# A change to a kernel

A Trainium2 kernel in Tile. Each change is traced through the code before it is run; then its result is given, and at the end why.

## The inputs

From the reference program:

~~~python
kernel_name = 'mk_flamingo_gated_d2_seqx_r2_a54e1a'
~~~

The reference program's inputs, by name, type and shape:

~~~text
x: float32 [8, 224, 512]
ctx_1024: float32 [8, 750, 512]
mask_BxSxS2_bf1: bool [8, 224, 750]
g_xattn: float32 [2]
g_ffn: float32 [2]
L0_xattn_Wq: float32 [512, 512]
L0_xattn_Wk: float32 [512, 512]
L0_xattn_Wv: float32 [512, 512]
L0_xattn_Wo: float32 [512, 512]
L0_ffn_w1: float32 [2048, 512]
L0_ffn_conv_w: float32 [2048, 1, 3]
L0_ffn_conv_b: float32 [2048]
L0_ffn_w2: float32 [512, 2048]
L1_xattn_Wq: float32 [512, 512]
L1_xattn_Wkv: float32 [512, 1024]
L1_xattn_Wo: float32 [512, 512]
L1_ffn_w_gate: float32 [1408, 512]
L1_ffn_w_up: float32 [1408, 512]
L1_ffn_w_down: float32 [512, 1408]
~~~

## The kernel

This version passes the check below. Parts that the changes do not touch are left out, as marked.

~~~python
from contextlib import ExitStack
import concourse.bass as bass
import concourse.tile as tile
from concourse import mybir
from concourse.masks import make_identity
F32 = mybir.dt.float32
BF16 = mybir.dt.bfloat16
U8 = mybir.dt.uint8
I32 = mybir.dt.int32
AF = mybir.ActivationFunctionType
ALU = mybir.AluOpType
AX = mybir.AxisListType
B, S, D = 8, 224, 512
M = 750
TP = 112
TF = 128
NF = B * S // TF
NT = S // TP
KC = D // 128
MH = M // 2
CP = 125
NKT = M // CP
HID0 = 2048
NC0 = HID0 // 128
HID1 = 1408
NC1 = HID1 // 128
CW = 352
QW = 704
BLK = 16
EPS = 1e-5
ROUND = 12582912.0
EXPONENT = 0x7F800000
STEP = 1.5 * 2.0**22
DOWN = 1.0 - 2.0**-23
MASKED = 3.0e38
class Net:
    def __init__(self, ctx, tc, t, out):
        self.ctx, self.tc, self.nc, self.t, self.out = ctx, tc, tc.nc, t, out
        self.flip = 0
    def pool(self, stack, name, bufs=1, side=None, space=None):
        kw = {}
        if side is not None:
            kw["side"] = side
        if space is not None:
            kw["space"] = space
        return stack.enter_context(self.tc.tile_pool(name=name, bufs=bufs, **kw))
    def ps(self, tag, shape, dtype=F32):
        pool, bufs = (self.psum, {"m": 2, "t": 1}[tag]) if tag in "mt" else self.core[tag]
        return pool.tile(shape, dtype, tag=tag, name=f"ps_{tag}", bufs=bufs)
    def psum_pool(self, stack, **tags):
        pool = self.pool(stack, "core", space=bass.MemoryType.PSUM)
        self.core = {tag: (pool, bufs) for tag, bufs in tags.items()}
    def evac(self, dst, src):
        self.flip ^= 1
        if self.flip:
            self.nc.scalar.copy(dst, src)
        else:
            self.nc.vector.tensor_copy(dst, src)
    def setup(self):
        nc, t = self.nc, self.t
        c = self.pool(self.ctx, "const", side="left")
        self.small = self.pool(self.ctx, "small", bufs=4, side="left")
        self.psum = self.pool(self.ctx, "psum", space=bass.MemoryType.PSUM)
        self.ident = c.tile([128, 128], F32, name="ident")
        make_identity(nc, self.ident)
        self.ident16 = c.tile([128, 128], BF16, name="ident16")
        nc.vector.tensor_copy(self.ident16, self.ident)
        self.pick = [c.tile([128, KC, CP], BF16, name=f"pick{n}") for n in range(2)]
        self.spread_r = c.tile([128, KC, 128], BF16, name="spread")
        for g in range(KC):
            for heads, pick in zip((16, 8), self.pick):
                one = c.tile([128, 1], F32, name="one", bufs=2)
                rows = self.ident.rearrange("p (h r) -> p h r", h=heads // KC)
                nc.vector.tensor_reduce(one, rows[:, :, 3 * g : 3 * g + 3], AX.XY, ALU.add)
                nc.vector.tensor_copy(pick[:, g, :], one.to_broadcast([128, CP]))
            own = c.tile([128, 2], F32, name="own", bufs=2)
            rows = self.ident.rearrange("p (h r) -> p h r", h=2)
            nc.vector.tensor_reduce(own, rows[:, :, 12 + 3 * g : 15 + 3 * g], AX.X, ALU.add)
            nc.vector.tensor_copy(
                self.spread_r[:, g, :].rearrange("p (h r) -> p h r", h=2),
                own.unsqueeze(2).to_broadcast([128, 2, 64]),
            )
        self.stat = [
            [c.tile([TP, NT, 128], BF16, name=f"stat{layer}_{n}") for n in range(2)]
# ... lines 85 to 88 left out
        self.ones = c.tile([128, 128], F32, name="ones")
        nc.gpsimd.memset(self.ones, 1.0)
        self.neghalf = c.tile([128, NT], F32, name="neghalf")
        nc.gpsimd.memset(self.neghalf, -0.5)
        graw = c.tile([128, 4], F32, name="graw")
        nc.sync.dma_start(out=graw, in_=t["gates"])
        self.gate = c.tile([128, 4], F32, name="gate")
        nc.scalar.activation(self.gate, graw, AF.Tanh)
        self.cw = c.tile([128, NC0, 3], F32, name="cw")
        self.cb = c.tile([128, NC0], F32, name="cb")
# ... lines 99 to 101 left out
        self.mid = [dram.tile([S, D], F32, name=f"mid{b}") for b in range(B)]
        self.last = dram.tile([B * S, D], F32, name="last")
        self.wd = dram.tile([128, NC1, D], F32, name="wd_quantized")
        self.xp = self.pool(self.ctx, "x", side="left")
    def load_x(self, src):
        x = self.xp.tile([TP, NT, D], F32, name="x", bufs=3)
        self.nc.sync.dma_start(out=x, in_=src.rearrange("(t p) d -> p t d", p=TP))
        return x
    def store_x(self, dst, x):
        self.nc.sync.dma_start(out=dst.rearrange("(t p) d -> p t d", p=TP), in_=x)
    def norm_stats(self, x):
        nc = self.nc
        mv = self.small.tile([TP, NT, 2], F32, name="mv")
        for i in range(NT):
            st = self.small.tile([TP, 6], F32, name="st")
            nc.vector.bn_stats(st, x[:, i, :])
            nc.vector.bn_aggr(mv[:, i, :], st)
        ve = self.small.tile([TP, NT], F32, name="ve")
        nc.vector.tensor_scalar(ve, mv[:, :, 1], EPS, None, ALU.add)
        rstd = self.small.tile([TP, NT], F32, name="rstd")
        nc.gpsimd.tensor_tensor(rstd, ve, self.neghalf[:TP], ALU.pow)
        return mv, rstd
    def normed(self, pool, x, i, mv, rstd):
        xn = pool.tile([TP, D], F32, name="xn")
        self.nc.vector.tensor_scalar(
            xn, x[:, i, :], mv[:, i, 0:1], rstd[:, i : i + 1], ALU.subtract, ALU.mult
        )
        return xn
    def transposed(self, dst, src, i):
        nc = self.nc
        half = src.dtype == BF16
        pt = self.ps("t", [128, KC, TP], BF16 if half else F32)
        ident = self.ident16 if half else self.ident
        for k in range(KC):
            nc.tensor.transpose(pt[:, k, :], src[:, k * 128 : (k + 1) * 128], ident[:TP, :TP])
        nc.scalar.copy(dst[:, :, i * TP : (i + 1) * TP], pt)
    def diagonals(self, cols):
        diags = []
        for col in cols:
            diags.append(self.small.tile([TP, TP], F32, name="diag", bufs=2))
            self.nc.vector.tensor_scalar(diags[-1], self.ident[:TP, :TP], col, None, ALU.mult)
        return diags
    def spread(self, dst, diags):
        nc = self.nc
        pb = self.ps("t", [128, S])
        for i, diag in enumerate(diags):
            nc.tensor.matmul(
                pb[:, i * TP : (i + 1) * TP], lhsT=self.ones[:TP, :], rhs=diag, start=True, stop=True
            )
        nc.scalar.copy(dst, pb)
    def pin(self):
        last = {}
        for ins in list(self.nc.cur_bb.bb.instructions):
            if ins.engine not in (
                mybir.EngineType.PE,
                mybir.EngineType.DVE,
                mybir.EngineType.Activation,
            ):
                continue
            if ins.engine in last:
                self.tc.add_manual_dep(
                    ins,
                    last[ins.engine].name,
                    mybir.DependencyInfo(
                        mybir.DependencyClass.NoSync, mybir.DependencyReason.DATA
                    ),
                    reason="traced order",
                )
            last[ins.engine] = ins
    def piece(self, queues):
# ... lines 172 to 182 left out
        return None
    def fill(self, us, *queues):
        while self.owed < us and self.piece(queues) is not None:
            pass
        self.owed = max(self.owed - us, 0)
    def pace(self, us, *queues):
        while self.behind < us and self.piece(queues) is not None:
            if self.apart:
                break
    def finish(self, queue):
        while self.piece([queue]) is not None:
            pass
        self.owed = 0
    def weight(self, name, ap):
        w = self.wpool.tile([128, KC, D], F32, name=name)
        self.nc.sync.dma_start(out=w, in_=ap.rearrange("(k p) e -> p k e", p=128))
        self.w[name] = w
    def load_ctx(self, n, c):
        ctx_b = self.t["ctx"][n % B].rearrange("(k p) m -> p k m", p=128)
        cx = self.att.tile([128, KC, MH], F32, name="cx", bufs=2)
        self.nc.sync.dma_start(out=cx, in_=ctx_b[:, :, c * MH : (c + 1) * MH])
        self.jobs.setdefault(n, {"b": n % B, "cx": []})["cx"].append(cx)
    def load_rest(self, n):
        b, job = n % B, self.jobs[n]
        job["x"] = self.load_x(self.t["x"][b] if n < B else self.mid[b])
        if n >= B:
            job["raw"] = self.load_masks(b)
    def keys(self, n, c, g):
        nc, job = self.nc, self.jobs[n]
        if "kT" not in job:
            job["kT"] = [
                self.att.tile([128, M], F32, name="kT", bufs=2 * KC) for _ in range(KC)
# ... lines 215 to 228 left out
    def queries(self, n):
        nc, pool, job = self.nc, self.att, self.jobs[n]
# ... lines 231 to 233 left out
        xnT = pool.tile([128, KC, S], F32, name="xnT")
# ... lines 235 to 239 left out
        qT = job["qT"] = pool.tile([128, KC, S], F32, name="qT", bufs=2)
        for g0 in range(0, KC, 2):
# ... lines 242 to 255 left out
    def keys_queries(self, n):
        q = self.queries(n)
        for c in range(2):
            for g in range(KC):
                yield from self.keys(n, c, g)
                if (c, g) in ((0, 0), (0, 1), (0, 3), (1, 0), (1, 1)):
                    yield next(q)
                if (c, g) == (1, 2):
                    yield from q
    def values(self, n):
        nc, job = self.nc, self.jobs[n]
        v = job["v"] = []
        for j in range(NKT):
            v.append(self.att.tile([CP, D], F32, name="v", bufs=NKT))
            c, at = divmod(j * CP, MH)
            pv = self.ps("m", [CP, D])
            for k in range(KC):
                nc.tensor.matmul(
                    pv,
                    lhsT=job["cx"][c][:, k, at : at + CP],
                    rhs=self.w["wv"][:, k, :],
                    start=k == 0,
                    stop=k == KC - 1,
                )
                if k < KC - 1:
                    yield 0.86, 0
            self.copy(v[j], pv)
            if n + 1 < 2 * B:
                if j % (NKT // 2) == NKT // 2 - 1:
                    self.load_ctx(n + 1, c)
                if j == NKT // 2 - 1:
                    self.load_rest(n + 1)
            yield 0.86, 0
    def project_out(self, n):
        nc, job = self.nc, self.jobs[n]
        x, aT = job["x"], job["aT"]
        for i in range(NT):
            po = self.ps("m", [TP, D])
            for g in range(KC):
                nc.tensor.matmul(
                    po,
                    lhsT=aT[:, g, i * TP : (i + 1) * TP],
                    rhs=self.w["wo"][:, g, :],
                    start=g == 0,
                    stop=g == KC - 1,
                )
                if g < KC - 1:
                    yield 0.86, 0
            xi = x[:, i, :]
            gcol = n // B
            nc.vector.scalar_tensor_tensor(
                xi, po, self.gate[:TP, gcol : gcol + 1], xi, ALU.mult, ALU.add
            )
            yield 0.86, 0.9
        if n >= B:
            b = job["b"]
            self.store_x(self.last[b * S : (b + 1) * S, :], x)
    def stat_rows(self, n, val):
        nc, pool = self.nc, self.att
        per, some = val.shape[2:]
        st = self.stat[n // B][n % 2]
        rows = st.rearrange("p t (h r) -> p t h r", h=per)[:, :, :, : 3 * some]
        rows = rows.rearrange("p t h (n c) -> p t h n c", c=3)
        left = val
        for part in range(3):
            piece = rows[:, :, :, :, part]
            nc.vector.tensor_copy(piece, left)
            if part < 2:
                rest = pool.tile([TP, NT, per, some], F32, name="rest", bufs=2)
# ... lines 325 to 327 left out
        def transposed():
            pt = self.ps("t", [128, NT, TP], BF16)
            for i in range(NT):
                nc.tensor.transpose(pt[:, i, :], st[:, i, :], self.ident16[:TP, :TP])
            sT = pool.tile([128, S], BF16, name="sT", bufs=2)
            nc.vector.tensor_copy(sT, pt.rearrange("p t q -> p (t q)"))
            return sT
        return transposed
    def weights_minus_max(self, heads, pick, sT, start):
        nc = self.nc
        for score, r, g, _, _ in heads:
            nc.tensor.matmul(
                score,
                lhsT=pick[r, g, :],
                rhs=sT[r, :].unsqueeze(1).to_broadcast([r.stop - r.start, 2, S]),
                start=start,
                stop=False,
            )
        for j in range(2):
            for score, r, _, q, k in heads:
                nc.tensor.matmul(
                    score[:, j * S : (j + 1) * S],
                    lhsT=k[r, j * CP : (j + 1) * CP],
                    rhs=q[r, :],
                    start=False,
                    stop=j == 1,
                )
    def attention16(self, n, early, late, beside):
        nc, pool, job = self.nc, self.att, self.jobs[n]
        kT, qT = job["kT"], job["qT"]
        rows = [slice(h * 32, (h + 1) * 32) for h in range(4)]
        part = pool.tile([TP, NT, KC, 4, 2], F32, name="part")
# ... lines 360 to 362 left out
                    sc = self.ps("quad", [TP, 4, 512])
# ... lines 364 to 380 left out
        val = pool.tile([TP, NT, KC, 4], F32, name="val")
# ... lines 382 to 391 left out
        sT = transposed()
        self.fill(0.7, late)
        self.behind = 0
        aT = job["aT"] = pool.tile([128, KC, S], F32, name="aT")
        for g in range(KC):
            pa = self.ps("pa", [128, 2, S])
            for j0 in range(0, NKT, 2):
                pw = self.ps("quad", [CP, 4, 512])
# ... lines 400 to 404 left out
                p = pool.tile([CP, 4, 2 * S], F32, name="p", bufs=2)
# ... lines 406 to 422 left out
            inv = pool.tile([128, 2, S], F32, name="inv")
# ... lines 424 to 427 left out
    def load_masks(self, b):
        nc, t = self.nc, self.t
        raws = []
        for i in range(NT):
            raws.append(self.att.tile([TP, M], U8, name="mraw", bufs=2))
            nc.sync.dma_start(out=raws[i], in_=t["mask"][b, i * TP : (i + 1) * TP, :])
        rawT = self.att.tile([CP, NKT, S], U8, name="mrawT")
        nc.sync.dma_start(out=rawT, in_=t["maskT"][b].rearrange("(j p) q -> p j q", p=CP))
        return raws, rawT
    def masks(self, raws, rawT):
        nc = self.nc
        masks = []
        for raw in raws:
            mb = self.att.tile([TP, 2, MH], BF16, name="mbias", bufs=2)
            nc.gpsimd.tensor_scalar(
                mb.rearrange("p c k -> p (c k)"), raw, -1.0, MASKED, ALU.add, ALU.mult
            )
            masks.append(mb)
        maskT = self.att.tile([CP, NKT, S], BF16, name="maskT")
        nc.gpsimd.tensor_scalar(maskT, rawT, -1.0, MASKED, ALU.add, ALU.mult)
        return masks, maskT
    def attention8(self, n, early, late, beside):
        self.copy = self.nc.vector.tensor_copy
        nc, pool, job = self.nc, self.att, self.jobs[n]
        kT, qT = job["kT"], job["qT"]
        rows = [slice(h * 64, (h + 1) * 64) for h in range(2)]
        masks, maskT = self.masks(*job["raw"])
        val = pool.tile([TP, NT, 2, 2, KC], F32, name="val8")
        total = pool.tile([TP, NT, 2, KC], F32, name="total")
        for g in range(KC):
            for i in range(NT):
                sc = self.ps("quad", [TP, 4, 512])
                for c in range(2):
                    for h, r in enumerate(rows):
                        nc.tensor.matmul(
                            sc[:, 2 * h + c, :MH],
                            lhsT=qT[r, g, i * TP : (i + 1) * TP],
                            rhs=kT[g][r, c * MH : (c + 1) * MH],
                            start=True,
                            stop=True,
                        )
                for h in range(2):
                    src = sc[:, 2 * h : 2 * h + 2, :MH]
                    mx = self.small.tile([TP, 1], F32, name="mx")
                    nc.vector.tensor_tensor_reduce(
                        out=src,
                        in0=src,
                        in1=masks[i],
                        scale=1.0,
                        scalar=-MASKED,
                        op0=ALU.add,
                        op1=ALU.max,
                        accum_out=mx,
                    )
                    nm = val[:, i, h, 0, g : g + 1]
                    nc.vector.tensor_scalar(nm, mx, -1.0e38, -1.0, ALU.max, ALU.mult)
                    nc.scalar.activation(
                        src, src, AF.Exp, bias=nm, accum_out=total[:, i, h, g : g + 1]
                    )
                self.fill(4.9, early, late)
                if g > 1 if n <= B + 1 else g < 2 and n == 2 * B - 1:
                    self.behind = 0
                    self.pace(0.1, beside)
        nc.vector.reciprocal(val[:, :, :, 1, :], total)
        transposed = self.stat_rows(n, val.rearrange("p t h w g -> p t h (w g)"))
        self.finish(early)
        self.copy = nc.scalar.copy
        self.fill(4.0, late)
        sT = transposed()
        self.fill(0.7, late)
        self.behind = -3.5 if n > B + 1 else 0
        aT = job["aT"] = pool.tile([128, KC, S], F32, name="aT")
        for g0 in range(0, KC, 2):
            heads = [(g, h, rows[h]) for g in (g0, g0 + 1) for h in range(2)]
            pi = self.ps("t", [128, 2, S])
            for g in range(g0, g0 + 2):
                nc.tensor.matmul(
                    pi[:, g - g0, :], lhsT=self.spread_r[:, g, :], rhs=sT, start=True, stop=True
                )
            inv = pool.tile([128, 2, S], F32, name="inv")
            nc.vector.tensor_copy(inv, pi)
            pa = self.ps("pa", [128, 2, S])
            for j0 in range(0, NKT, 2):
                pw = self.ps("quad", [CP, 4, 512])
                for at in range(4):
                    nc.tensor.matmul(
                        pw[:, at, : 2 * S],
                        lhsT=self.ident16[:CP, :CP],
                        rhs=maskT[:, j0 : j0 + 2, :],
                        start=True,
                        stop=False,
                    )
                self.weights_minus_max(
                    [
                        (pw[:, at, : 2 * S], r, g, qT[:, g, :], kT[g][:, j0 * CP : (j0 + 2) * CP])
                        for at, (g, h, r) in enumerate(heads)
                    ],
                    self.pick[1], sT, False,
                )
                p = pool.tile([CP, 4, 2 * S], F32, name="p", bufs=2)
                nc.scalar.activation(p, pw[:, :, : 2 * S], AF.Exp)
                if self.behind > 0:
                    self.behind = max(self.behind - 6.5, 0)
                if n < 2 * B - 1:
                    self.pace(3.0 if n == B else 1.0, beside)
                self.fill({B: 4.5, 2 * B - 1: 4.7}.get(n, 2.3), late)
                self.pace(6.0 if n == B else 1.0, beside)
                for j in (j0, j0 + 1):
                    for at, (g, h, r) in enumerate(heads):
                        col = g * 128 + h * 64
                        nc.tensor.matmul(
                            pa[r, g - g0, :],
                            lhsT=job["v"][j][:, col : col + 64],
                            rhs=p[:, at, (j - j0) * S : (j - j0 + 1) * S],
                            start=j == 0 and g == g0,
                            stop=j == NKT - 1 and g > g0,
                        )
            nc.vector.tensor_tensor(aT[:, g0 : g0 + 2, :], pa, inv, ALU.mult)
        self.finish(late)
    def ternary(self, stage, dst, src):
        nc = self.nc
        part = self.small.tile([128, 8], F32, name="part", bufs=2)
        pieces = []
        for i in range(8):
            pieces.append(stage.tile([128, HID0 // 2], F32, name="wst", bufs=8))
            nc.sync.dma_start(out=pieces[i], in_=src(i))
        for i in range(8):
            nc.vector.tensor_reduce(
                part[:, i : i + 1], pieces[i], AX.X, ALU.add, apply_absolute_value=True
            )
            yield 0, 1.2
        psum = self.ps("t", [128, 8])
        nc.tensor.matmul(psum, lhsT=self.ones, rhs=part, start=True, stop=True)
        tot = self.small.tile([128, 1], F32, name="wtot", bufs=2)
        nc.vector.tensor_reduce(tot, psum, AX.X, ALU.add)
        mean = stage.tile([128, 1], F32, name="wmean", bufs=2)
        nc.vector.tensor_scalar(mean, tot, 1.0 / (D * HID0), 1e-5, ALU.mult, ALU.max)
        inv = self.small.tile([128, 1], F32, name="winv", bufs=2)
        nc.vector.reciprocal(inv, mean)
        for i in range(8):
            ch = pieces[i]
            nc.vector.tensor_scalar(ch, ch, inv, 1.0, ALU.mult, ALU.min)
            nc.vector.tensor_scalar(ch, ch, -1.0, ROUND, ALU.max, ALU.add)
            nc.vector.tensor_scalar(dst(i), ch, ROUND, None, ALU.subtract)
            yield 0, 1.9
        return mean
    def ffn0_weights(self, pool, stage):
        t = self.t
        self.w1 = pool.tile([128, KC, HID0], BF16, name="w1")
        self.w2 = pool.tile([128, NC0, D], BF16, name="w2")
        w2 = self.w2.rearrange("p (i c) e -> p i (c e)", c=4)
        def piece(i):
            return i // 2, slice(i % 2 * (HID0 // 2), (i % 2 + 1) * (HID0 // 2))
        def at(m, i):
            r, cols = piece(i)
            return m[:, r, cols]
        def src(m, i):
            r, cols = piece(i)
            return t[m][r * 128 : (r + 1) * 128, cols]
# ... lines 587 to 589 left out
        self.worth1 = pool.tile([128, 1], F32, name="worth1")
        nc.vector.tensor_scalar(self.worth1, m1, 1.0 / 127.0, None, ALU.mult)
        self.worth2 = pool.tile([128, 1], F32, name="worth2")
# ... lines 593 to 595 left out
    def ffn0_setup(self, pool):
        self.hp = [pool.tile([128, 2, S + 2], F32, name=f"hp{i}") for i in range(2)]
        for h in self.hp:
            self.nc.gpsimd.memset(h, 0.0)
    def row_scales(self, most, least, worth):
        nc = self.nc
        mc = self.small.tile([TP, 1], F32, name="mc")
        nc.vector.tensor_scalar(mc, most, least, None, ALU.max)
        rc = self.small.tile([TP, 1], F32, name="rc")
        nc.vector.reciprocal(rc, mc)
        up = self.small.tile([TP, 1], F32, name="up")
        nc.vector.tensor_scalar(up, rc, 127.0, None, ALU.mult)
        down = self.small.tile([TP, 1], F32, name="down", bufs=6)
        nc.vector.tensor_tensor(down, mc, worth[:TP], ALU.mult)
        return up, down
    def ffn0(self, pool, n):
        nc, job = self.nc, self.jobs[n]
# ... lines 613 to 615 left out
        xqT = pool.tile([128, KC, S], BF16, name="xqT")
        downs, xqs = [], []
        for i in range(NT):
            xn = self.normed(pool, x, i, mv, rstd)
            most = self.small.tile([TP, 1], F32, name="most")
# ... lines 621 to 624 left out
            xqs.append(pool.tile([TP, D], BF16, name="xq", bufs=2))
# ... lines 626 to 632 left out
        bc = pool.tile([128, S], F32, name="bc")
# ... lines 634 to 636 left out
        hs = job["hs"] = pool.tile([128, NC0, S], F32, name="hs")
        mx = pool.tile([128, 2, S], F32, name="hmx")
        top = mx[:, 0, :]
        ys = {}
        def product(g):
# ... lines 642 to 654 left out
            y = ys[g] = pool.tile([128, 2, S], F32, name="y", bufs=3)
# ... lines 656 to 664 left out
        def taps(g):
            hp, y = self.hp[g % len(self.hp)], ys[g]
            for c in range(2):
                for tap, at in ((0, 0), (2, 2)):
                    nc.vector.scalar_tensor_tensor(
                        y[:, c, :],
                        hp[:, c, at : at + S],
                        self.cw[:, 2 * g + c, tap : tap + 1],
                        y[:, c, :],
                        ALU.mult,
                        ALU.add,
                    )
# ... lines 677 to 711 left out
        most = [self.small.tile([TP, 1], F32, name="most") for _ in range(NT)]
# ... lines 713 to 722 left out
        uc = pool.tile([128, S], F32, name="bc")
# ... lines 724 to 728 left out
        for c in range(0, NC0, 4):
# ... lines 730 to 733 left out
            nc.vector.tensor_scalar(
                hq[:, part, :S], hs[:, part, :], ROUND, -ROUND, ALU.add, ALU.add
            )
            yield 0, 1.7
    def ffn0_out(self, n, banks="t"):
        nc, job = self.nc, self.jobs[n]
        x, hq = job["x"], job["hq"]
        for i in range(NT):
            po = self.ps(banks[i % len(banks)], [TP, D])
            for c in range(NC0):
                nc.tensor.matmul(
                    po,
                    lhsT=hq[:, c, i * TP : (i + 1) * TP],
# ... lines 747 to 749 left out
                )
                if c % 4 == 3 and c < NC0 - 1:
                    yield 0.86, 0
            xi = x[:, i, :]
            nc.vector.scalar_tensor_tensor(xi, po, job["downs"][i], xi, ALU.mult, ALU.add)
            yield 0.86, 0.9
        self.store_x(self.mid[job["b"]], x)
    def fp4(self, pool, dst, src, n, bufs=1):
        nc = self.nc
        rows, nb = src.shape[0], n // BLK
        def new(name, width):
            most = D if n <= D else QW
            full = most * width // n
            return pool.tile([rows, full], F32, name=f"{name}{most}", bufs=bufs)[:, :width]
        def blocks(ap):
            return ap.rearrange("p (b k) -> p b k", k=BLK)
        def wide(ap):
            return ap.unsqueeze(2).to_broadcast([rows, nb, BLK])
        most, scale, inv = (new(f"q_{x}", nb) for x in ("most", "scale", "inv"))
        nc.vector.tensor_reduce(most, blocks(src), AX.X, ALU.max, apply_absolute_value=True)
        nc.vector.tensor_scalar(scale, most, 1.0 / 6.0, 1e-12, ALU.mult, ALU.max)
        nc.vector.reciprocal(inv, scale)
        a, e = new("q_a", n), new("q_e", n)
        nc.vector.scalar_tensor_tensor(
            blocks(a), blocks(src), DOWN, wide(inv), ALU.mult, ALU.mult
        )
        nc.vector.tensor_scalar(
            e.bitcast(I32), a.bitcast(I32), EXPONENT, None, ALU.bitwise_and
        )
        nc.vector.tensor_scalar(e, e, 1.0, STEP, ALU.max, ALU.mult)
        nc.vector.tensor_tensor(a, a, e, ALU.add)
        nc.vector.tensor_tensor(a, a, e, ALU.subtract)
        nc.gpsimd.tensor_tensor(blocks(dst), blocks(a), wide(scale), ALU.mult)
    def fp4_weights(self, work, puts):
        nc = self.nc
        pieces = [
            (put, src, r, c0, min(D, n_cols - c0))
            for put, src, n_rows, n_cols in puts
            for r in range(n_rows // 128)
            for c0 in range(0, n_cols, D)
        ]
        def load(n):
            _, src, r, c0, width = pieces[n]
            raw = work.tile([128, D], F32, name="wraw", bufs=2)[:, :width]
            nc.sync.dma_start(out=raw, in_=src[r * 128 : (r + 1) * 128, c0 : c0 + width])
            return raw
        def transposed(n, q):
            put, _, r, c0, width = pieces[n]
            nk = width // 128
            pt = self.ps("t", [128, nk, 128])
            for k in range(nk):
                nc.tensor.transpose(pt[:, k, :], q[:, k * 128 : (k + 1) * 128], self.ident)
            put(pt, c0 // 128, r)
        raw = load(0)
        for n in range(len(pieces)):
            ahead = load(n + 1) if n + 1 < len(pieces) else None
            q = work.tile([128, D], F32, name="wq4", bufs=2)[:, : pieces[n][-1]]
            self.fp4(work, q, raw, pieces[n][-1])
            yield 0, 4.0
            if n:
                transposed(n - 1, before)
                yield 0.45, 0
            raw, before = ahead, q
        transposed(len(pieces) - 1, q)
    def kept(self, dst):
        def put(pt, k, r):
            self.evac(dst[:, k : k + pt.shape[1], r * 128 : (r + 1) * 128], pt)
        return put
    def sent(self, work, dst):
        def put(pt, k, r):
            nk = pt.shape[1]
            some = work.tile([128, 4, 128], F32, name="wsome", bufs=2)
            self.evac(some[:, :nk, :], pt)
            self.nc.sync.dma_start(
                out=dst[:, k : k + nk, r * 128 : (r + 1) * 128], in_=some[:, :nk, :]
            )
        return put
    def ffn1_in(self, work, f, x, xn, xqT, bufs):
        nc = self.nc
        nc.sync.dma_start(out=x, in_=self.last[f * TF : (f + 1) * TF, :])
        st = self.small.tile([TF, 6], F32, name="st1")
        nc.vector.bn_stats(st, x)
        mv = self.small.tile([TF, 2], F32, name="mv1")
        nc.vector.bn_aggr(mv, st)
        ve = self.small.tile([TF, 1], F32, name="ve1")
        nc.vector.tensor_scalar(ve, mv[:, 1:2], EPS, None, ALU.add)
        rstd = self.small.tile([TF, 1], F32, name="rstd1")
        nc.gpsimd.tensor_tensor(rstd, ve, self.neghalf[:, 0:1], ALU.pow)
        yield 0, 1.2
        nc.vector.tensor_scalar(xn, x, mv[:, 0:1], rstd, ALU.subtract, ALU.mult)
        self.fp4(work, xn, xn, D, bufs)
        yield 0, 5.0
        pt = self.ps("t", [128, KC, TF])
        for k in range(KC):
            nc.tensor.transpose(pt[:, k, :], xn[:, k * 128 : (k + 1) * 128], self.ident)
        self.evac(xqT, pt)
        yield 0.45, 0
    def ffn1_hidden(self, xqT, h, gate, banks):
        nc = self.nc
        for c0 in range(0, HID1, CW):
            pg, pu = banks()
            for ps, wt in ((pg, self.wg), (pu, self.wu)):
                for k in range(KC):
                    nc.tensor.matmul(
                        ps[:, :CW],
                        lhsT=xqT[:, k, :],
                        rhs=wt[:, k, c0 : c0 + CW],
                        start=k == 0,
                        stop=k == KC - 1,
                    )
                    if ps is pg or k < KC - 1:
                        yield 0.6, 0
            th = gate()
            nc.scalar.activation(th, pg[:, :CW], AF.Tanh, scale=0.5)
            nc.vector.scalar_tensor_tensor(th, th, 1.0, pg[:, :CW], ALU.add, ALU.mult)
            nc.vector.scalar_tensor_tensor(
                h[:, c0 : c0 + CW], th, 0.5, pu[:, :CW], ALU.mult, ALU.mult
            )
            yield 0.6, 1.2
    def ffn1_out(self, pool, f, x, h, wd):
        nc = self.nc
        hqT = pool.tile([128, NC1, TF], F32, name="hqT", bufs=2)
        for k0 in range(0, NC1, 4):
            nk = min(4, NC1 - k0)
            pt = self.ps("th", [128, nk, TF])
            for k in range(k0, k0 + nk):
                nc.tensor.transpose(pt[:, k - k0, :], h[:, k * 128 : (k + 1) * 128], self.ident)
            self.evac(hqT[:, k0 : k0 + nk, :], pt)
        po = self.ps("m", [TF, D])
        for k in range(NC1):
            nc.tensor.matmul(
                po, lhsT=hqT[:, k, :], rhs=wd[:, k, :], start=k == 0, stop=k == NC1 - 1
            )
        y = pool.tile([TF, D], F32, name="yout", bufs=2)
        nc.vector.scalar_tensor_tensor(y, po, self.gate[:, 3:4], x, ALU.mult, ALU.add)
        nc.sync.dma_start(out=self.out[f * TF : (f + 1) * TF, :], in_=y)
    def ffn1_first(self, work):
        some = self.wpool.tile([128, KC, D], F32, name="wk")
        flat = self.wpool.tile([128, KC * D], F32, name="wq")
        self.head = {
            "x": [some[:, i, :] for i in range(3)],
            "xn": some[:, 3, :],
            "h": [flat[:, :HID1]],
            "xqT": flat[:, HID1 : HID1 + D].rearrange("p (k t) -> p k t", k=KC),
        }
        h = self.head
        yield from self.ffn1_in(work, 0, h["x"][0], h["xn"], h["xqT"], 1)
    def ffn1_head(self, work, beside):
        h = self.head
        flat = self.wpool.tile([128, KC * D], F32, name="wv")
        h["h"].append(flat[:, :HID1])
        def quantized(h):
            for c0 in range(0, HID1, D):
                part = h[:, c0 : min(c0 + D, HID1)]
                self.fp4(work, part, part, part.shape[1])
                yield 0, 4.0
        for f in range(2):
            ahead = self.ffn1_in(work, f + 1, h["x"][f + 1], h["xn"], h["xqT"], 1)
            for i, cost in enumerate(
                self.ffn1_hidden(
                    h["xqT"],
                    h["h"][f],
                    lambda: flat[:, HID1 : HID1 + CW],
                    lambda: [self.ps("m", [TF, CW]) for _ in range(2)],
                )
            ):
                yield cost
                if i % 8 == 7 and i < 16:
                    yield next(ahead)
            yield from ahead
            if f == 0:
                beside.append(quantized(h["h"][f]))
    def ffn1(self, pool, wd):
        def quantized(h):
            for c0 in range(0, HID1, QW):
                self.fp4(pool, h[:, c0 : c0 + QW], h[:, c0 : c0 + QW], QW, bufs=2)
        def banks():
            ps = self.ps("big", [TF, 2, 512])
            return ps[:, 0, :], ps[:, 1, :]
        x, h, xqT = self.head["x"], self.head["h"], self.head["xqT"]
        waiting = [(0, x[0], h[0]), (1, x[1], h[1])]
        x = x[2]
        quantized(h[1])
        for f in range(2, NF):
            h = pool.tile([TF, HID1], F32, name="h", bufs=3)
            for _ in self.ffn1_hidden(
                xqT, h, lambda: pool.tile([TF, CW], F32, name="gth", bufs=2), banks
            ):
                pass
            waiting.append((f, x, h))
            if f + 1 < NF:
                x = pool.tile([TF, D], F32, name="xf", bufs=5)
                xn = pool.tile([TF, D], F32, name="xn1", bufs=2)
                xqT = pool.tile([128, KC, TF], F32, name="xqT1", bufs=2)
                for _ in self.ffn1_in(pool, f + 1, x, xn, xqT, 2):
                    pass
            quantized(h)
            self.ffn1_out(pool, *waiting.pop(0), wd)
        for tile_ in waiting:
            self.ffn1_out(pool, *tile_, wd)
    def run(self):
        t = self.t
        self.setup()
        self.owed, self.behind, self.jobs, self.w = 0, 0, {}, {}
        self.copy = self.nc.scalar.copy
        right, w0 = ExitStack(), ExitStack()
        self.wpool = self.pool(self.ctx, "attw", side="right")
        self.att = self.pool(right, "att", side="right")
        self.psum_pool(right, quad=1, pa=1)
        w0pool = self.pool(w0, "ffn0w", side="left")
        stage_stack = ExitStack()
        sources = (
            {"wk": t["L0_Wk"], "wq": t["L0_Wq"], "wv": t["L0_Wv"], "wo": t["L0_Wo"]},
# ... lines 963 to 973 left out
        for name in ("wq", "wv", "wo"):
            self.weight(name, sources[0][name])
        beside = [self.ffn0_weights(w0pool, self.pool(stage_stack, "stage", side="left"))]
        self.finish([self.keys(0, 0, g) for g in range(KC)] + [self.queries(0), self.keys(0, 1, 0)])
        prep = ExitStack()
        def last_weights():
            w0.close()
            w1pool = self.pool(self.ctx, "ffn1w", side="left")
            self.wg = w1pool.tile([128, KC, HID1], F32, name="wg")
            self.wu = w1pool.tile([128, KC, HID1], F32, name="wu")
            self.ppool = self.pool(prep, "prep", side="left")
            yield from self.fp4_weights(
                self.ppool,
                (
                    (self.kept(self.wg), t["w_gate"], HID1, D),
                    (self.kept(self.wu), t["w_up"], HID1, D),
                    (self.sent(self.ppool, self.wd), t["w_down"], D, HID1),
                ),
            )
        for n in range(2 * B):
            early, late = [self.values(n)], []
            if n == 0:
                early = [self.keys(0, 1, g) for g in range(1, KC)] + early
            if n:
                early.insert(0, self.project_out(n - 1))
            if 2 <= n <= B:
                early.insert(0, self.ffn0_out(n - 2, ("t", "pa")))
            if n + 1 == B:
                self.weight("wk", sources[1]["wk"])
                self.weight("wq", sources[1]["wq"])
            if n == B:
                self.weight("wv", sources[1]["wv"])
            if n == 1:
                stage_stack.close()
                f0pool = self.pool(w0, "ffn0", side="left")
                self.ffn0_setup(f0pool)
            if 1 <= n <= B:
                beside.append(self.ffn0(f0pool, n - 1))
            if n == B:
                beside += [self.ffn0_out(B - 1), last_weights()]
            if n + 1 < 2 * B:
                late.append(self.keys_queries(n + 1))
            else:
                beside.insert(0, self.ffn1_first(self.ppool))
                late.append(self.ffn1_head(self.ppool, beside))
            (self.attention16 if n < B else self.attention8)(n, early, late, beside)
            if n == B:
                self.weight("wo", sources[1]["wo"])
            if n < B:
                self.finish(beside)
        self.finish(beside)
        self.finish([self.project_out(2 * B - 1)])
        self.pin()
        prep.close()
        right.close()
        with ExitStack() as last:
            self.psum_pool(last, big=2, th=1)
            wdpool = self.pool(last, "ffn1d", side="left")
            wd = wdpool.tile([128, NC1, D], F32, name="wd")
            self.nc.sync.dma_start(out=wd, in_=self.wd)
            self.ffn1(self.pool(last, "ffn1", side="right"), wd)
def kernel(
    x,
# ... lines 1037 to 1054 left out
):
# ... lines 1056 to 1058 left out
    def laid(a):
        return np.ascontiguousarray(a)
# ... lines 1061 to 1086 left out
    t = {
        name: nc.dram_tensor(
# ... lines 1089 to 1092 left out
    out = nc.dram_tensor("out_0", (B * S, D), F32, kind="ExternalOutput").ap()
# ... lines 1094 to 1098 left out
~~~

## The check

Each version is built for the chip and then run in the instruction-level simulator with its race detector on. The run must end, and the outputs must be finite and agree with the reference within bounds. A version can fail by a data race, a semaphore race, a deadlock, NaN or inf, wrong values, a read of memory that it has not written, or a refusal by the build. The simulator fills memory that was never written with NaN and refuses most reads of bytes that still belong to an earlier tile. Tile gives a tile its slot at its first write; tiles of one tag take their slots in the order in which the code first writes them, while other ready work may be reordered; a deadlock over slots is found when the kernel is built. The race detector takes semaphore waits and drains, with what follows from them, as order. Queue order serves between TensorE's matmuls and transposes, except in the row-tile case below; on another engine it does not order a compute instruction's write after an earlier compute instruction's read, whatever the distance. It also counts as data races, when nothing orders them, two engines on one PSUM bank and 32-partition quadrant, reads included; two matmuls from different row tiles of one tiling mode into one bank and quadrant; and two Pool instructions in which different Q7 cores both read or both write the same 16 partitions, the cores being counted from each operand's start partition. A wait on an engine's compute instruction covers its earlier compute instructions. Most reads of SBUF or PSUM bytes last written under another tensor's name are refused, padding included.

## Change 1, to the kernel above

~~~diff
--- before.py
+++ after.py
@@ -49,7 +49,7 @@
         return pool.tile(shape, dtype, tag=tag, name=f"ps_{tag}", bufs=bufs)
     def psum_pool(self, stack, **tags):
         pool = self.pool(stack, "core", space=bass.MemoryType.PSUM)
-        self.core = {tag: (pool, bufs) for tag, bufs in tags.items()}
+        self.core.update({tag: (pool, bufs) for tag, bufs in tags.items()})
     def evac(self, dst, src):
         self.flip ^= 1
         if self.flip:
@@ -61,6 +61,7 @@
         c = self.pool(self.ctx, "const", side="left")
         self.small = self.pool(self.ctx, "small", bufs=4, side="left")
         self.psum = self.pool(self.ctx, "psum", space=bass.MemoryType.PSUM)
+        self.core = {}
         self.ident = c.tile([128, 128], F32, name="ident")
         make_identity(nc, self.ident)
         self.ident16 = c.tile([128, 128], BF16, name="ident16")
@@ -456,18 +457,18 @@
         total = pool.tile([TP, NT, 2, KC], F32, name="total")
         for g in range(KC):
             for i in range(NT):
-                sc = self.ps("quad", [TP, 4, 512])
+                sc = [self.ps("half", [TP, 2, 512]) for _ in rows]
                 for c in range(2):
                     for h, r in enumerate(rows):
                         nc.tensor.matmul(
-                            sc[:, 2 * h + c, :MH],
+                            sc[h][:, c, :MH],
                             lhsT=qT[r, g, i * TP : (i + 1) * TP],
                             rhs=kT[g][r, c * MH : (c + 1) * MH],
                             start=True,
                             stop=True,
                         )
                 for h in range(2):
-                    src = sc[:, 2 * h : 2 * h + 2, :MH]
+                    src = sc[h][:, :, :MH]
                     mx = self.small.tile([TP, 1], F32, name="mx")
                     nc.vector.tensor_tensor_reduce(
                         out=src,
@@ -484,8 +485,8 @@
                     nc.scalar.activation(
                         src, src, AF.Exp, bias=nm, accum_out=total[:, i, h, g : g + 1]
                     )
-                self.fill(4.9, early, late)
-                if g > 1 if n <= B + 1 else g < 2 and n == 2 * B - 1:
+                self.fill(3.85, early, late)
+                if n > B + 1 or g > 1:
                     self.behind = 0
                     self.pace(0.1, beside)
         nc.vector.reciprocal(val[:, :, :, 1, :], total)
@@ -495,54 +496,67 @@
         self.fill(4.0, late)
         sT = transposed()
         self.fill(0.7, late)
-        self.behind = -3.5 if n > B + 1 else 0
+        self.behind = 0
         aT = job["aT"] = pool.tile([128, KC, S], F32, name="aT")
-        for g0 in range(0, KC, 2):
-            heads = [(g, h, rows[h]) for g in (g0, g0 + 1) for h in range(2)]
-            pi = self.ps("t", [128, 2, S])
-            for g in range(g0, g0 + 2):
-                nc.tensor.matmul(
-                    pi[:, g - g0, :], lhsT=self.spread_r[:, g, :], rhs=sT, start=True, stop=True
+        before = None
+        def values(g, j0, p, pa, inv):
+            for j in (j0, j0 + 1):
+                for h, r in enumerate(rows):
+                    col = g * 128 + h * 64
+                    nc.tensor.matmul(
+                        pa[r, g % 2, :],
+                        lhsT=job["v"][j][:, col : col + 64],
+                        rhs=p[:, h, (j - j0) * S : (j - j0 + 1) * S],
+                        start=j == 0,
+                        stop=j == NKT - 1,
+                    )
+            if g % 2 and j0 + 2 == NKT:
+                nc.vector.tensor_tensor(aT[:, g - 1 : g + 1, :], pa, inv, ALU.mult)
+        for g in range(KC):
+            for j0 in range(0, NKT, 2):
+                pw = self.ps("half", [CP, 2, 512])
+                k = kT[g][:, j0 * CP : (j0 + 2) * CP]
+                self.weights_minus_max(
+                    [(pw[:, h, : 2 * S], r, g, qT[:, g, :], k) for h, r in enumerate(rows)],
+                    self.pick[1], sT, True,
                 )
-            inv = pool.tile([128, 2, S], F32, name="inv")
-            nc.vector.tensor_copy(inv, pi)
-            pa = self.ps("pa", [128, 2, S])
-            for j0 in range(0, NKT, 2):
-                pw = self.ps("quad", [CP, 4, 512])
-                for at in range(4):
-                    nc.tensor.matmul(
-                        pw[:, at, : 2 * S],
-                        lhsT=self.ident16[:CP, :CP],
-                        rhs=maskT[:, j0 : j0 + 2, :],
-                        start=True,
-                        stop=False,
-                    )
-                self.weights_minus_max(
-                    [
-                        (pw[:, at, : 2 * S], r, g, qT[:, g, :], kT[g][:, j0 * CP : (j0 + 2) * CP])
-                        for at, (g, h, r) in enumerate(heads)
-                    ],
-                    self.pick[1], sT, False,
+                both = pw[:, :, : 2 * S]
+                nc.vector.tensor_tensor(
+                    both.rearrange("p h (j q) -> p h j q", j=2),
+                    both.rearrange("p h (j q) -> p h j q", j=2),
+                    maskT[:, j0 : j0 + 2, :].unsqueeze(1).to_broadcast([CP, 2, 2, S]),
+                    ALU.add,
                 )
-                p = pool.tile([CP, 4, 2 * S], F32, name="p", bufs=2)
-                nc.scalar.activation(p, pw[:, :, : 2 * S], AF.Exp)
-                if self.behind > 0:
-                    self.behind = max(self.behind - 6.5, 0)
-                if n < 2 * B - 1:
-                    self.pace(3.0 if n == B else 1.0, beside)
-                self.fill({B: 4.5, 2 * B - 1: 4.7}.get(n, 2.3), late)
-                self.pace(6.0 if n == B else 1.0, beside)
-                for j in (j0, j0 + 1):
-                    for at, (g, h, r) in enumerate(heads):
-                        col = g * 128 + h * 64
+                p = pool.tile([CP, 4, 2 * S], F32, name="p", bufs=2)[:, :2, :]
+                nc.scalar.activation(p, both, AF.Exp)
+                if n <= B + 1:
+                    self.behind = max(self.behind - 3.2, 0)
+                    self.pace(1.5, beside)
+                elif n < 2 * B - 1:
+                    self.behind = 0
+                    self.pace(0.1, beside)
+                self.fill({B: 2.3, 2 * B - 1: 2.4}.get(n, 1.5), late)
+                if n == 2 * B - 1:
+                    self.behind = 0
+                    self.pace(0.1, beside)
+                if before is not None:
+                    values(*before)
+                if g % 2 == 0 and j0 == 0:
+                    pi = self.ps("t", [128, 2, S])
+                    for k in range(2):
                         nc.tensor.matmul(
-                            pa[r, g - g0, :],
-                            lhsT=job["v"][j][:, col : col + 64],
-                            rhs=p[:, at, (j - j0) * S : (j - j0 + 1) * S],
-                            start=j == 0 and g == g0,
-                            stop=j == NKT - 1 and g > g0,
+                            pi[:, k, :],
+                            lhsT=self.spread_r[:, g + k, :],
+                            rhs=sT,
+                            start=True,
+                            stop=True,
                         )
-            nc.vector.tensor_tensor(aT[:, g0 : g0 + 2, :], pa, inv, ALU.mult)
+                    inv = pool.tile([128, 2, S], F32, name="inv")
+                    nc.vector.tensor_copy(inv, pi)
+                    pa = self.ps("pa", [128, 2, S])
+                before = g, j0, p, pa, inv
+        self.fill(2.0, late)
+        values(*before)
         self.finish(late)
     def ternary(self, stage, dst, src):
         nc = self.nc
@@ -754,7 +768,10 @@
             nc.vector.scalar_tensor_tensor(xi, po, job["downs"][i], xi, ALU.mult, ALU.add)
             yield 0.86, 0.9
         self.store_x(self.mid[job["b"]], x)
-    def fp4(self, pool, dst, src, n, bufs=1):
+    def fp4(self, *args):
+        for _ in self.fp4_steps(*args):
+            pass
+    def fp4_steps(self, pool, dst, src, n, bufs=1):
         nc = self.nc
         rows, nb = src.shape[0], n // BLK
         def new(name, width):
@@ -769,6 +786,7 @@
         nc.vector.tensor_reduce(most, blocks(src), AX.X, ALU.max, apply_absolute_value=True)
         nc.vector.tensor_scalar(scale, most, 1.0 / 6.0, 1e-12, ALU.mult, ALU.max)
         nc.vector.reciprocal(inv, scale)
+        yield 0, 1.0
         a, e = new("q_a", n), new("q_e", n)
         nc.vector.scalar_tensor_tensor(
             blocks(a), blocks(src), DOWN, wide(inv), ALU.mult, ALU.mult
@@ -776,10 +794,12 @@
         nc.vector.tensor_scalar(
             e.bitcast(I32), a.bitcast(I32), EXPONENT, None, ALU.bitwise_and
         )
+        yield 0, 1.1
         nc.vector.tensor_scalar(e, e, 1.0, STEP, ALU.max, ALU.mult)
         nc.vector.tensor_tensor(a, a, e, ALU.add)
         nc.vector.tensor_tensor(a, a, e, ALU.subtract)
         nc.gpsimd.tensor_tensor(blocks(dst), blocks(a), wide(scale), ALU.mult)
+        yield 0, 1.6
     def fp4_weights(self, work, puts):
         nc = self.nc
         pieces = [
@@ -804,8 +824,7 @@
         for n in range(len(pieces)):
             ahead = load(n + 1) if n + 1 < len(pieces) else None
             q = work.tile([128, D], F32, name="wq4", bufs=2)[:, : pieces[n][-1]]
-            self.fp4(work, q, raw, pieces[n][-1])
-            yield 0, 4.0
+            yield from self.fp4_steps(work, q, raw, pieces[n][-1])
             if n:
                 transposed(n - 1, before)
                 yield 0.45, 0
@@ -837,8 +856,8 @@
         nc.gpsimd.tensor_tensor(rstd, ve, self.neghalf[:, 0:1], ALU.pow)
         yield 0, 1.2
         nc.vector.tensor_scalar(xn, x, mv[:, 0:1], rstd, ALU.subtract, ALU.mult)
-        self.fp4(work, xn, xn, D, bufs)
-        yield 0, 5.0
+        yield 0, 0.6
+        yield from self.fp4_steps(work, xn, xn, D, bufs)
         pt = self.ps("t", [128, KC, TF])
         for k in range(KC):
             nc.tensor.transpose(pt[:, k, :], xn[:, k * 128 : (k + 1) * 128], self.ident)
@@ -901,8 +920,7 @@
         def quantized(h):
             for c0 in range(0, HID1, D):
                 part = h[:, c0 : min(c0 + D, HID1)]
-                self.fp4(work, part, part, part.shape[1])
-                yield 0, 4.0
+                yield from self.fp4_steps(work, part, part, part.shape[1])
         for f in range(2):
             ahead = self.ffn1_in(work, f + 1, h["x"][f + 1], h["xn"], h["xqT"], 1)
             for i, cost in enumerate(
@@ -914,7 +932,7 @@
                 )
             ):
                 yield cost
-                if i % 8 == 7 and i < 16:
+                if i % 5 == 2 and i < 25:
                     yield next(ahead)
             yield from ahead
             if f == 0:
@@ -922,7 +940,7 @@
     def ffn1(self, pool, wd):
         def quantized(h):
             for c0 in range(0, HID1, QW):
-                self.fp4(pool, h[:, c0 : c0 + QW], h[:, c0 : c0 + QW], QW, bufs=2)
+                self.fp4(pool, h[:, c0 : c0 + QW], h[:, c0 : c0 + QW], QW, 2)
         def banks():
             ps = self.ps("big", [TF, 2, 512])
             return ps[:, 0, :], ps[:, 1, :]
@@ -955,7 +973,9 @@
         right, w0 = ExitStack(), ExitStack()
         self.wpool = self.pool(self.ctx, "attw", side="right")
         self.att = self.pool(right, "att", side="right")
-        self.psum_pool(right, quad=1, pa=1)
+        self.psum_pool(right, pa=1)
+        banks = ExitStack()
+        self.psum_pool(banks, quad=1)
         w0pool = self.pool(w0, "ffn0w", side="left")
         stage_stack = ExitStack()
         sources = (
@@ -1003,6 +1023,8 @@
                 self.weight("wq", sources[1]["wq"])
             if n == B:
                 self.weight("wv", sources[1]["wv"])
+                banks.close()
+                self.psum_pool(banks, half=2)
             if n == 1:
                 stage_stack.close()
                 f0pool = self.pool(w0, "ffn0", side="left")
@@ -1025,6 +1047,7 @@
         self.finish([self.project_out(2 * B - 1)])
         self.pin()
         prep.close()
+        banks.close()
         right.close()
         with ExitStack() as last:
             self.psum_pool(last, big=2, th=1)
~~~

### Trace

1. The diff, hunk by hunk.
 - `psum_pool` updates `self.core`; `setup` makes it empty.
 - attention8 scores: one 4-bank `quad` tile becomes two 2-bank `half` tiles. The fill goes from 4.9 to 3.85, and the phase-1 pacing condition changes.
 - attention8 weights: loop per `g` and `j0` with a 2-bank `pw`. The mask is added by VectorE instead of an identity matmul, `values` runs one trip late, and `pi`, `inv`, `pa` are made per pair of `g`.
 - `fp4` becomes a wrapper over the generator `fp4_steps`, which yields after the scale, after the exponent, and at the end.
 - `fp4_weights`, `ffn1_in` and the head's `quantized` use `yield from self.fp4_steps`.
 - `ffn1_head` advances `ahead` on `i % 5 == 2 and i < 25`; `ffn1` passes `bufs` by position.
 - `run`: `pa` and `quad` go in separate pools; `quad` is replaced by `half=2` at n == B; `banks.close()` at the end.

2. PSUM space. Tag m takes 2 banks, t 1, pa 1 and quad 4, which is 8. After `banks.close()`, `half=2` of `[.,2,512]` F32 takes 2 × 2 = 4, again 8. Attention8 no longer names `quad`, and its printed uses end with attention16. Final stage: `big=2` × 2 banks, th 1, m 2, t 1 = 8, after `half` and `pa` are closed. Whether `product` or `keys` name `quad` is in lines left out.

3. Score matmuls. For h = 0 rows 0-63 write `sc[0]`, and for h = 1 rows 64-127 write `sc[1]`. Do two row tiles meet in one bank? `sc[h][:, c, :MH]` gives each h its own two banks, and 375 × 4 = 1500 B fits a bank. The two tiles are first written h = 0, then h = 1, and are both read by `activation` before the next trip. No cycle.

4. Weights. `weights_minus_max(..., True)` starts each bank with the pick matmul over 448 columns (1792 B), then adds k·q for j = 0, 1 with `start=False`. One h per bank again, so each bank's matmuls come from one row tile. The mask add reads `both` (PSUM, fp32) and `maskT` (SBUF, bf16) and writes fp32 PSUM: one PSUM input, which the Trainium skill's PSUM page requires. The last two dims merge on both sides, leaving a 2 × 448 pattern with a zero step on the mask. Values are 0 or about -3e38 plus a score and at most +1e38, so they stay finite.

5. `pa` groups. At g = 0, j = 0, `start` clears the bits for `r`'s two quadrants; j runs to 5. At g = 1, j = 0, `start` clears the whole bank's bits in those quadrants. Does that lose g = 0's sum? Per the PSUM page only bits are cleared, and g = 0 has received its last matmul by then, so the data stays. h = 0 and h = 1 use different quadrants.

6. The late `values`. Trip 0: `before` is None, then `pi`, `inv`, `pa` are made. Trip 1 runs `values` for trip 0. At g = 2, j0 = 0, `values(*before)` ends g = 1 and reads the old `pa` and `inv`; only then are new ones made. `p` has 2 slots: trip k+1 rewrites the slot of trip k-1, whose reads were issued in trip k. The last is `values(*before)` after `self.fill(2.0, late)`. Only `[:, :2, :]` of `p` is written, and only that is read.

7. `fp4_steps` state. Tags `q_most512`, `q_scale512`, `q_inv512`, `q_a512`, `q_e512` come from `pool.tile(..., bufs=bufs)`, with `bufs=1` for `ppool`. After the first yield `scale` and `inv` are live; `inv` is read in step two, and `scale` by the GpSimd product in step three. Formerly `fp4` emitted all of it at once. Can another generator on `ppool` start between two yields?

8. Sharing in n = 2B-1 = 15. `beside.insert(0, self.ffn1_first(self.ppool))` and `late.append(self.ffn1_head(self.ppool, beside))` use the same pool. Inside `ffn1_head`, `ahead` is `ffn1_in(work, ..., 1)`, hence `fp4_steps` with width 512 and one buffer. After f = 0, `beside.append(quantized(h["h"][f]))` adds pieces of widths 512, 512 and 384, padded by `full` to the same tags. Late is drawn by `fill`, beside by `pace`, in turn.

9. The trips. Late hidden work is 4 × 8 = 32 yields of 0.6 per f, or 19.2. Phase one fills 8 × 3.85 = 30.8, against early work of 24 × 0.86 + 8 × 0.86 = 27.5, so about 3.3 goes to late. Then come 4.0 + 0.7, then 2.4 per weights trip. f = 0 ends about trip 5 of 12, taking the left-out `piece` as charging the first yield value. From there each trip does `self.behind = 0; self.pace(0.1, beside)`, which takes at least one step of `quantized`. Nine steps are needed, so it lasts beyond the next few trips.

10. For f = 1, `ahead` advances at i = 2, 7, 12, 17, 22: statistics, normalise, fp4 step one, two, three. i = 12 comes some 7.8 later, about trip 8; i = 22 some 13.8 later, about trip 10 or 11. So A (`ahead`) is suspended with `scale` live for more than two trips, while B (`quantized`) takes a step in each. Three steps make a block, so B soon begins a new block within that span, or is already inside one when A begins.

11. The consequence. Suppose A has done step one and B starts a block. B's VectorE write of `q_scale512` needs A's slot, which is released only after A's `nc.gpsimd.tensor_tensor(blocks(dst), blocks(a), wide(scale), ALU.mult)`. That needs A's `a`, written by VectorE instructions traced after B's. Can the scheduler move A's forward? `pin` adds a dependency from each VectorE instruction to the previous one in traced order, over this whole part. So B waits for A and A is queued behind B. The mirrored case, A starting inside B's block, closes the same cycle.

12. A smaller shift of the timings does not help: A's span covers ten 0.6 yields, more than one 2.4 fill, so a pace always falls inside it while `beside` holds fp4 work. A backlog of `last_weights` (34 pieces, three steps each) would collide the same way, since `insert(0, ...)` may put `ffn1_first` ahead of a suspended block. The deferred `fp4` calls in `ffn1` are drained whole, with `bufs` 2, and are not affected.

13. Weighing. The PSUM restructuring holds on the printed lines. The fault is the splitting of `fp4` into resumable steps over single-buffer tags shared by `late` and `beside`, under a pinned VectorE order. The slot cycle would be met at build, before any value is computed. Remaining doubt lies in the unseen `piece`, which could keep the two generators apart. The forecast is a deadlock over slots.

Verdict before the run: it deadlocks (chance of passing: 22 in 100).

### Result

The version deadlocked.

~~~text
DeadlockException: Deadlock detected!
Tile ps_m_12836 (needed by I-12838, InstMatmult from kernel.py::872) is waiting for a slot of tag 'm' of pool 'psum' (bufs=2); all of that tag's slots are held by ps_m_12772, ps_m_12773.
Tile q_scale512_12825 (needed by I-12828, InstTensorScalarPtr from kernel.py::787) is waiting for a slot of tag 'q_scale512' (without tag= or offset=, a tile's tag is its name) of pool 'prep' (bufs=1); all of that tag's slots are held by q_scale512_12805.
If the tiles on a line above must be live at the same time, raise bufs= for their tag or give some of them another tag.
  line 1117, in kernel: with tile.TileContext(nc) as tc, ExitStack() as ctx:
~~~

## Trying a fix

Step 11 found it: `q_scale512_12825` waits for the one slot that `q_scale512_12805` holds in pool 'prep', an open block queued behind it on VectorE. The `ps_m_12836` line follows from that stall. The repair chosen here is to end an open block before another starts, while keeping three yields per block.

~~~diff
--- before.py
+++ after.py
@@ -63,4 +63,5 @@
         self.psum = self.pool(self.ctx, "psum", space=bass.MemoryType.PSUM)
         self.core = {}
+        self.open_block = iter(())
         self.ident = c.tile([128, 128], F32, name="ident")
         make_identity(nc, self.ident)
@@ -772,5 +773,11 @@
         for _ in self.fp4_steps(*args):
             pass
-    def fp4_steps(self, pool, dst, src, n, bufs=1):
+    def fp4_steps(self, *args):
+        for _ in self.open_block:
+            pass
+        block = self.open_block = self.fp4_block(*args)
+        for _ in range(3):
+            yield next(block, (0, 1.2))
+    def fp4_block(self, pool, dst, src, n, bufs=1):
         nc = self.nc
         rows, nb = src.shape[0], n // BLK
~~~

A new block first emits the open block's remaining instructions, so no write waits on later VectorE work, and no SBUF is added. A drained block still yields three times, so `next(ahead)` at i = 22 stops before the transposes that overwrite `xqT`. Remaining risks are the unseen `piece` and faults in the PSUM rewrite that the deadlock hid, such as wrong values or a bank race; these look smaller than the chance of passing. Chance of passing: 80 in 100.

The patched version passed the check.

The run confirms that the build and the simulated run now complete; the patched version was not run on a chip. The patch cures the fault for the check: a block finishes before the next first-writes its tags. It gives up overlap of two blocks and some of the spacing, since a drained block emits its rest at once. Up to the first start of a block inside another, the patched code traces the same steps as before, so at least one open block was drained part-way; whether that was the block of `ahead` is not shown.

## Why change 1 failed

The rule comes from the message and the stated Tile behaviour: with `bufs=1`, a tile's first write waits until the earlier tile of its tag is released. That release needs the holder's last reader, and `pin()` keeps VectorE in traced order, so the last reader must not depend on VectorE work traced after the waiting write. In the passing kernel each `fp4` ran whole before its yield, which kept that order. The message does not name the two generators; likely they are `ahead` and an fp4 generator in `beside`.

On a chip. The build stops while the instructions are being ordered, so no program exists and nothing reaches a chip.

The trace in hindsight. The forecast of a deadlock over slots was right. Steps 7, 8, 10 and 11 decided it, and they hold. Recounted: 4 × 8 = 32 yields and 19.2 per f; 24 + 8 yields of 0.86 give 27.5; i = 12 and 22 lie ten yields, 6.0, apart; 11 + 11 + 12 = 34 pieces. All agree. The trip numbers in step 9 rest on the left-out `piece`, and the choice of `quantized` as partner remains a likelihood. The trace did not foresee the message's line about tag `m`. The result settles the doubt in step 13 over whether `piece` keeps the generators apart: it does not. The patched version passed with the PSUM restructuring in place, which bears out step 13's view of it within the check.

To carry over. When a helper that ran whole becomes a generator, list the tags live across each new yield, with their `bufs`, and check whether other interleaved generators can first-write more tiles of a tag than it has slots left, above all where a pinned engine order keeps the holder from finishing first.
